# A change to a kernel

A Trainium2 kernel in raw Bass. Each change is traced through the code before it is run; then its result is given, and at the end why.

## The inputs

From the reference program:

~~~python
kernel_name = 'mk_xattn_ffn_d2_seqx_r8_94d4c2'
~~~

The reference program's inputs, by name, type and shape:

~~~text
x: float32 [4, 256, 256]
ctx_2048: float32 [4, 256, 256]
mask_BxSxS2_ff0: float32 [4, 256, 256]
L0_ffn_w_gate_up: float32 [2048, 256]
L0_ffn_w_proj: float32 [256, 1024]
L1_xattn_wq: float32 [256, 256]
L1_xattn_bq: float32 [256]
L1_xattn_wk: float32 [256, 256]
L1_xattn_bk: float32 [256]
L1_xattn_wv: float32 [256, 256]
L1_xattn_bv: float32 [256]
L1_xattn_wo: float32 [256, 256]
L1_xattn_bo: float32 [256]
L1_ffn_ln_w: float32 [256]
L1_ffn_ff_ln_w: float32 [256]
L1_ffn_wq: float32 [256, 2048]
L1_ffn_wk: float32 [256, 512]
L1_ffn_wv: float32 [256, 512]
L1_ffn_wo: float32 [2048, 256]
L1_ffn_wg: float32 [256, 16]
L1_ffn_w1: float32 [16, 256, 256]
L1_ffn_w3: float32 [16, 256, 256]
L1_ffn_w2: float32 [16, 256, 256]
~~~

## The kernel

This version passes the check below. Parts that the changes do not touch are left out, as marked.

~~~python
import concourse.bass as bass
from concourse import mybir
from contextlib import ExitStack
F32 = mybir.dt.float32
F16 = mybir.dt.float16
BF16 = mybir.dt.bfloat16
I32 = mybir.dt.int32
U16 = mybir.dt.uint16
ALU = mybir.AluOpType
ACT = mybir.ActivationFunctionType
AX = mybir.AxisListType
P = 128
B, S, D = 4, 256, 256
TOKENS = B * S
T = TOKENS // P
KB = D // P
TB = S // P
CHUNK = 512
CHUNKS = TOKENS // CHUNK
TC = CHUNK // P
LN_EPS = 1e-5
FP8_MAX = 448.0
FP8_LEAST_NORMAL = 2.0 ** -6
FP8_ROUND = 1.5 * 2.0 ** 20
INT_ROUND = 1.5 * 2.0 ** 23
ACT_EPS, W_EPS = 1e-4, 1e-6
Q8_EPS = 1e-8
H0 = 1024
J0 = H0 // P
U0 = CHUNKS * J0
FFN_EPS = 1.1920928955078125e-07
PIECES = 3
SUMS = PIECES * 4
XH, XD = 16, 16
SLOT = 32
XG = XH * SLOT // P
XU = XG * TB
NH, NG, HD = 32, 8, 64
GH = NH // NG
AU = NG * TB
QF = NH * HD
OB = QF // P
NE = 16
TOP_K = 4
WS = 64.0
NEG = -1e30
ARENA = 32768
def build(nc, a, out):
    top = ExitStack()
    with top:
        def sb(name, shape, dt):
            return top.enter_context(nc.sbuf_tensor(name, shape, dt))
        def sem(name):
            return top.enter_context(nc.semaphore(name))
# ... lines 55 to 136 left out
        cq = c0([B, KB, S], BF16)
        w32 = c0([PIECES, 2048], F32)
        w_bf = c0([PIECES, 2048], BF16)
        w_abs = c0([PIECES, 2048], BF16)
        w_sc = c0([PIECES, 2048], BF16)
        c_scaled, c_tmp = (t.rearrange("p b k (m n) -> p (b k m) n", m=2)
                           for t in (carver(at, at + 2048)([B, KB, S], F32) for at in (20480, 22528)))
        h_hi, h_lo = ([c0([J0, CHUNK], F16), t[:, :, :].rearrange("p t d -> p (t d)").bitcast(F16)
                       .rearrange("p (j n) -> p j n", j=J0)] for t in (work, work2))
        h_sq = c0([2, CHUNK], F32)
        w_sg = c0([PIECES, 2048], BF16)
        silu0 = c0([2, CHUNK], F32)
        h0 = carver(0, 4096)([J0, CHUNK], F32)
        wq_hi = carver(14336, 16384)([KB, QF], F16)
        wq_lo = carver(16384, 18432)([KB, QF], F16)
# ... lines 152 to 155 left out
        wkv_lo = ckv([2, KB, NG * HD], F16)
        stage = carver(5120, 9216)([2, 2048], F32)
        c1 = carver(0, 4096)
        qy = c1([XG, S], F32)
# ... lines 160 to 209 left out
        ps = top.enter_context(nc.psum_tensor("ps", [P, 8, 512], F32))[:, :, :]
# ... lines 211 to 217 left out
        ctx_loaded = sem("ctx_loaded")
        w0_loaded = [sem(f"w0_loaded{i}") for i in range(PIECES)]
        xw_loaded = sem("xw_loaded")
        vec_step = sem("vec_step")
# ... lines 222 to 247 left out
        w0_signed = sem("w0_signed")
        w0_ready = sem("w0_ready")
        src_ready = sem("src_ready")
        blocks_transposed = sem("blocks_transposed")
# ... lines 252 to 268 left out
        stage_loaded = [sem(f"stage_loaded{i}") for i in range(2)]
        fw_hi_ready = sem("fw_hi_ready")
        fw_ready = sem("fw_ready")
        bq4_ready = sem("bq4_ready")
# ... lines 273 to 311 left out
        a_pt = sem("a_pt")
        a_pt2 = sem("a_pt2")
        a_o = sem("a_o")
        a_rec = sem("a_rec")
        a_o_read = sem("a_o_read")
        ot_transposed = sem("ot_transposed")
        ot_hi_ready = sem("ot_hi_ready")
        ot_ready = sem("ot_ready")
        wo_out = sem("wo_out")
        x4_added = sem("x4_added")
        logits_out = sem("logits_out")
        logits_shifted = sem("logits_shifted")
        logits_exp = sem("logits_exp")
        e_loaded = [sem(f"e_loaded{i}") for i in range(2)]
        e_hi_ready = sem("e_hi_ready")
        e_ready = sem("e_ready")
        m_hidden = sem("m_hidden")
        m_silu = sem("m_silu")
        m_act = sem("m_act")
        m_act_hi = sem("m_act_hi")
        m_split = sem("m_split")
        m_out = sem("m_out")
        m_added = sem("m_added")
        stored = sem("stored")
        block = top.enter_context(nc.Block())
        FW = 5
        FW_DMAS = [1, 1, 2, 1, 1]
        FW_AT = [4, 6, 8, 10, 12]
        def bank_like(bank, dst):
            if len(dst.shape) == 2:
                return ps[:, bank, :]
            return ps[:, bank, :].rearrange("p (k d) -> p k d", k=KB)
        def turn_bank(n):
            return (6, 7, 0, 1, 2, 3, 4, 5, 6, 7, 2, 3)[n]
        def heads_bank(bank):
            return ps_h[:, bank, :].rearrange("p (h q) -> p h q", q=P)
        def stage_parts(a, i):
            st = stage[:, i % 2, :]
            if i < 2:
                return [(st, a["wq"].rearrange("(k p) h -> k p h", p=P)[i])]
            if i == 2:
                halves = st.rearrange("p (w k h) -> p w k h", w=2, k=KB)
                return [(halves[:, j, :, :], a[n].rearrange("(k p) h -> p k h", p=P)) for j, n in enumerate(("wk", "wv"))]
            o = (i - 3) * (OB // 2)
            return [(st.rearrange("p (o d) -> p o d", d=D),
                     a["wo"].rearrange("(o p) d -> p o d", p=P)[:, o:o + OB // 2, :])]
        def stage_target(i, hi):
            if i < 2:
                return (wq_hi if hi else wq_lo)[:, i, :]
            if i == 2:
                return (wkv_hi if hi else wkv_lo).rearrange("p w k h -> p (w k h)")
            o = (i - 3) * (OB // 2)
            return (wo_hi if hi else wo_lo)[:, o:o + OB // 2, :].rearrange("p o d -> p (o d)")
        def stage_wait(eng, i):
            eng.wait_ge(stage_loaded[i % 2], 16 * sum(FW_DMAS[i % 2:i + 1:2]))
        def load_expert(sp, a, e, slot):
            for j, name in enumerate(("w1", "w3", "w2")):
                sp.dma_start(e32[slot][:, j, :].rearrange("p (k h) -> p k h", k=KB),
                             a[name].rearrange("e (k p) h -> e p k h", p=P)[e]).then_inc(e_loaded[slot], 16)
        @block.sync
        def _(sp):
# ... lines 373 to 376 left out
            for i in range(2):
                sp.dma_start(w32[:, i, :], a["w_gate_up_t"].rearrange("(k p) h -> k p h", p=P)[i])\
                    .then_inc(w0_loaded[i], 16)
            sp.dma_start(w32[:, 2, :].rearrange("p (j d) -> p j d", j=J0),
                         a["w_proj_t"].rearrange("(j p) d -> p j d", p=P)).then_inc(w0_loaded[2], 16)
            consts = [(ones_col, "ones_col"), (neg_dup, "neg_dup"), (bq, "bq"), (bk, "bk"), (ln_w, "ln_w"), (ff_ln_w, "ff_ln_w")]
# ... lines 383 to 394 left out
            for i in range(FW):
                if i == 0:
                    sp.wait_ge(w0_cast, 2 * PIECES)
                if i >= 2:
                    sp.wait_ge(fw_ready, i - 1)
# ... lines 400 to 415 left out
        CONSTS = 12 * 16
        @block.gpsimd
        def _(pool):
            steps = 0
            def link(ins):
                nonlocal steps
                steps += 1
                ins.then_inc(pool_step, 1)
                pool.wait_ge(pool_step, steps)
            link(nc.gpsimd.memset(half_neg[:, :], -0.5))
            pool.wait_ge(mats_loaded, 48)
            for dst, src in ((group_ones, group_ones32), (ident_bf, ident), (ident_h, ident), (causal, causal32)):
                nc.gpsimd.tensor_copy(dst[:, :], src[:, :]).then_inc(const_cast, 1)
            def root_layernorm(n):
                pool.wait_ge(stats_ready, n + 1)
                link(nc.gpsimd.tensor_scalar(shifted[:, :], meanvar[:, :, 1], LN_EPS, 0.0, ALU.add, ALU.add))
                nc.gpsimd.tensor_tensor(rstd[:, :], shifted[:, :], half_neg[:, :], ALU.pow)\
                    .then_inc(rstd_ready, 1)
            root_layernorm(0)
            pool.wait_ge(ctx_amax_part, 1)
            nc.gpsimd.partition_all_reduce(wamax[:, :], wamax[:, :], P, bass.bass_isa.ReduceOp.max)\
                .then_inc(ctx_amax_all, 1)
            def signed_scale(i):
                pool.wait_ge(w0_clipped, i + 1)
                nc.gpsimd.tensor_tensor(w_sg[:, i, :], w_sg[:, i, :], w_sc[:, i, :], ALU.mult).then_inc(w0_signed, 1)
            signed_scale(0)
            signed_scale(1)
            for t in range(T):
                pool.wait_ge(fp8_scaled, t + 1)
                nc.gpsimd.tensor_tensor(x[:, t, :], x[:, t, :], work[:, t, :], ALU.add).then_inc(fp8_added, 1)
            root_layernorm(1)
            pool.wait_ge(cq_rounded, 1)
            link(nc.gpsimd.tensor_scalar(c_tmp, ctx_b, WS, 1.0, ALU.mult, ALU.mult))
            pool.wait_ge(ct_hi_ready, 1)
            nc.gpsimd.tensor_tensor(ct_lo[:, :, :, :].rearrange("p b k (m n) -> p (b k m) n", m=2), c_tmp,
                                    ct_hi[:, :, :, :].rearrange("p b k (m n) -> p (b k m) n", m=2), ALU.subtract)\
                .then_inc(ct_ready, 1)
            signed_scale(2)
            for u in range(U0):
                c, j = u // J0, u % J0
                pool.wait_ge(h0_hi_ready, u + 1)
                nc.gpsimd.tensor_tensor(h_lo[c][:, j, :], h0[:, j, :], h_hi[c][:, j, :], ALU.subtract)\
                    .then_inc(h0_split, 1)
                if u == J0 + 1 or u == U0 - 1:
                    n = 0 if u < U0 - 1 else 1
                    pool.wait_ge(ms0_ready, n + 1)
                    nc.gpsimd.tensor_tensor(inv0, ms0, half_neg[:, 0:TC], ALU.pow).then_inc(inv0_ready, 1)
            root_layernorm(2)
            pool.wait_ge(const_loaded, CONSTS)
            nc.gpsimd.tensor_scalar(bq4[:, :], bq[:, :], 0.25, 1.0, ALU.mult, ALU.mult).then_inc(bq4_ready, 1)
            with pool.Fori(0, B) as b:
                pool.wait_ge(x_scores, b * XU)
                for g in range(XG):
                    pool.wait_ge(xk_y, b * XG + g + 1)
                    nc.gpsimd.tensor_tensor(kl[:, g, :], ky[:, g, :], kh[:, g, :], ALU.subtract).then_inc(xk_ready, 1)
            root_layernorm(3)
            def root_rms(n):
                pool.wait_ge(stats_ready, n)
                link(nc.gpsimd.tensor_tensor(shifted[:, :], meanvar[:, :, 0], meanvar[:, :, 0], ALU.mult))
                link(nc.gpsimd.tensor_tensor(shifted[:, :], shifted[:, :], meanvar[:, :, 1], ALU.add))
                link(nc.gpsimd.tensor_scalar(shifted[:, :], shifted[:, :], LN_EPS, 0.0, ALU.add, ALU.add))
                nc.gpsimd.tensor_tensor(rstd2[:, :], shifted[:, :], half_neg[:, :], ALU.pow)\
                    .then_inc(rstd_ready, 1)
            pool.wait_ge(rstd_ready, 4)
            link(nc.gpsimd.tensor_tensor(shifted[:, :], rstd[:, :], rstd[:, :], ALU.mult))
            link(nc.gpsimd.tensor_tensor(shifted[:, :], shifted[:, :], meanvar[:, :, 1], ALU.mult))
            link(nc.gpsimd.tensor_scalar(shifted[:, :], shifted[:, :], LN_EPS, 0.0, ALU.add, ALU.add))
            nc.gpsimd.tensor_tensor(rstd2[:, :], shifted[:, :], half_neg[:, :], ALU.pow).then_inc(rstd_ready, 1)
            with pool.Fori(0, B) as b:
                for t in range(TB):
                    for c in range(5):
                        n = t * 5 + c
                        buf = n % 2
                        pool.wait_ge(tok_hi, b * 10 + n + 1)
                        y = yb[:, buf, :].rearrange("p (h d) -> p h d", d=HD)
                        if c:
                            last = nc.gpsimd.tensor_tensor(q2[t][:, c * 8 - 8:c * 8, 1, :], y,
                                                           q2[t][:, c * 8 - 8:c * 8, 0, :], ALU.subtract)
                        else:
                            nc.gpsimd.tensor_tensor(kb2[t][:, :, 0, :], y, ka[t][:, :, 0, :], ALU.subtract)
                            last = nc.gpsimd.tensor_tensor(kb2[t][:, :, 1, :], y, ka[t][:, :, 1, :], ALU.subtract)
                        last.then_inc(tok_split, 1)
            root_rms(5)
            with pool.Fori(0, NE // 2) as i:
                for n in range(4):
                    pool.wait_ge(m_act_hi, (4 * i + n) * 2 + 2)
                    nc.gpsimd.tensor_tensor(act_lo[:, n % 2, :, :], act32[:, n % 2, :, :], act_hi[:, n % 2, :, :],
                                            ALU.subtract).then_inc(m_split, 1)
        @block.scalar
        def _(act):
            def expert_hi_now(slot):
                nc.scalar.activation(e_hi[:, slot, :, :, :].rearrange("p w k h -> p (w k h)"),
                                     e32[slot].rearrange("p w h -> p (w h)"), ACT.Copy, scale=WS)\
                    .then_inc(e_hi_ready, 1)
            for i in range(PIECES):
                act.wait_ge(w0_loaded[i], 16)
                nc.scalar.activation(w_abs[:, i, :], w32[:, i, :], ACT.Abs).then_inc(w0_cast, 1)
                nc.scalar.activation(w_bf[:, i, :], w32[:, i, :], ACT.Copy).then_inc(w0_cast, 1)
            def group_means(i):
                act.wait_ge(w0_sums, i + 1)
                nc.scalar.activation(w_sc[:, i // 4, (i % 4) * 512:(i % 4) * 512 + 512], ps[:, 4 + i % 4, :],
                                     ACT.Copy, scale=1.0 / 64).then_inc(w0_scale, 1)
            for i in range(8):
                group_means(i)
            act.wait_ge(ctx_scale_set, 1)
            for n in range(16):
                nc.scalar.activation(c_scaled[:, n, :], ctx_b[:, n, :], ACT.Copy, scale=wrecip[:, n:n + 1])\
                    .then_inc(ctx_scaled, 1)
            for i in range(8, SUMS):
                group_means(i)
            for k in range(KB):
                act.wait_ge(q_transposed, k + 1)
                nc.scalar.activation(q_t[:, k, :], ps_bf[:, k, :], ACT.Copy).then_inc(qt_ready, 1)
            nc.scalar.activation(ct_hi[:, :, :, :], ctx32, ACT.Copy, scale=WS).then_inc(ct_hi_ready, 1)
            act.wait_ge(fp8_scale_set, 1)
            for t in range(T):
                act.wait_ge(fp8_product, t + 1)
                for m in range(2):
                    nc.scalar.activation(work[:, t, m * P:(m + 1) * P], ps[:, (t % 4) * 2, m * P:(m + 1) * P],
                                         ACT.Copy, scale=fp8_scale[:, t, 0, m:m + 1]).then_inc(fp8_first, 1)
            def split_hi(m, scale):
                for c in range(CHUNKS):
                    for k in range(KB):
                        act.wait_ge(blocks_transposed, 4 * m + c * KB + k + 1)
                        nc.scalar.activation(xt_hi[:, k, c * CHUNK:(c + 1) * CHUNK], ps[:, c * KB + k, :],
                                             ACT.Identity, scale=1.0 if scale is None else scale[:, k:k + 1])\
                            .then_inc(xt_hi_ready, 1)
            split_hi(0, None)
            def h0_hi(u):
                act.wait_ge(h0_ready, u + 1)
                nc.scalar.activation(h_hi[u // J0][:, u % J0, :], h0[:, u % J0, :], ACT.Copy).then_inc(h0_hi_ready, 1)
                if u >= 2:
                    act.wait_ge(ms_out, u - 1)
                nc.scalar.activation(h_sq[:, u % 2, :], h0[:, u % J0, :], ACT.Square).then_inc(h0_squared, 1)
            for u in range(U0):
                act.wait_ge(gate_up, u + 1)
                if u >= 2:
                    act.wait_ge(h0_ready, u - 1)
                nc.scalar.activation(silu0[:, u % 2, :], ps[:, (u % 2) * 2, :], ACT.Silu).then_inc(silu0_ready, 1)
                if u:
                    h0_hi(u - 1)
                if u in FW_AT:
                    i = FW_AT.index(u)
                    act.wait_ge(w0_ready, PIECES)
                    stage_wait(act, i)
                    nc.scalar.activation(stage_target(i, True), stage[:, i % 2, :], ACT.Copy, scale=WS)\
                        .then_inc(fw_hi_ready, 1)
            h0_hi(U0 - 1)
            act.wait_ge(xw_loaded, 64)
            for i, (dst, src) in enumerate(((xwk_hi, xwk), (xwv_hi, xwv))):
                nc.scalar.activation(dst[:, :, :], src[:, :, :], ACT.Copy, scale=WS).then_inc(xw_hi_ready, 1)
            for i, dst in enumerate((xwq_hi[:, 0, :], xwq_hi[:, 1, :], xwo_hi[:, :, :])):
                act.wait_ge(x8w_transposed, i + 1)
                nc.scalar.activation(dst, bank_like(4 + i, dst), ACT.Copy, scale=WS).then_inc(xw_hi_ready, 1)
            act.wait_ge(const_loaded, CONSTS)
            nc.scalar.activation(wg_hi[:, :, :], wg[:, :, :], ACT.Copy, scale=WS).then_inc(xw_hi_ready, 1)
            split_hi(1, None)
            act.wait_ge(bq4_ready, 1)
            def cross_hi(b, dst, bank, projected, bias, scale, signal):
                for g in range(XG):
                    act.wait_ge(projected, b * XG + g // 2 * 2 + 2)
                    nc.scalar.activation(dst[:, g, :], ps[:, bank + g // 2, (g % 2) * S:(g % 2) * S + S], ACT.Identity,
                                         bias=bias[:, g:g + 1], scale=scale).then_inc(signal, 1)
            def cross_q(b):
                cross_hi(b, qh, 0, xq_proj, bq4, 0.25 / WS, xq_h)
            def cross_k(b):
                cross_hi(b, kh, 2, xk_proj, bk, 1.0 / (WS * WS), xk_h)
            def exponentials(b, i):
                n = b * XU + i
                act.wait_ge(x_max, n + 1)
                if i >= 2 or not isinstance(b, int) or b:
                    act.wait_ge(x_pt_trans, n - 1)
                for h in range(4):
                    nc.scalar.activation(xp[:, i % 2, h, :], masked[:, i % 2, h, :], ACT.Exp,
                                         bias=xnm[:, i % 4, h:h + 1]).then_inc(x_exp, 1)
            def cross_attend(b, more):
                def pt_second(u):
                    n = b * XU + u
                    act.wait_ge(x_pt_trans, n + 1)
                    if u >= 2:
                        act.wait_ge(x_o, n - 1)
                    nc.scalar.activation(xpt[:, u % 2, 1, :], ps[:, 5, :], ACT.Copy).then_inc(x_pt2, 1)
                def output(u):
                    act.wait_ge(x_o, b * XU + u + 1)
                    nc.scalar.activation(xot[:, u % TB, u // TB, :], ps[:, 6 + u % 2, 0:P], ACT.Copy)\
                        .then_inc(x_o_read, 1)
                for i in range(2, XU + 4):
# ... lines 603 to 619 left out
            with act.Fori(0, B - 1) as b:
                cross_attend(b, True)
            cross_attend(B - 1, False)
            split_hi(2, None)
            split_hi(3, ln_w)
            def token_hi(b, n):
                t, c = n // 6, n % 6
                if c == 5:
                    act.wait_ge(proj, b * 12 + n + 1)
                    nc.scalar.activation(av[:, t, :], ps[:, c, :], ACT.Copy, scale=1.0 / WS).then_inc(v_ready, 1)
                    return
                m = t * 5 + c
                act.wait_ge(roped, b * 10 + m + 1)
                y = yb[:, m % 2, :].rearrange("p (h d) -> p h d", d=HD)
                if c:
                    last = nc.scalar.activation(q2[t][:, c * 8 - 8:c * 8, 0, :], y, ACT.Copy)
                else:
                    last = nc.scalar.activation(ka[t][:, :, :, :], y.unsqueeze(2).broadcast_to([P, NG, 2, HD]), ACT.Copy)
                last.then_inc(tok_hi, 1)
            def turned_tokens(b):
                for n in (0, 3, 6, 9):
                    t, i = n // 6, n % 6
                    act.wait_ge(tok_transposed, b * 12 + n + 1)
                    dst = qt[:, i * 8 - 16:i * 8 - 8, t * P:(t + 1) * P] if i else kat[:, :, t * P:(t + 1) * P]
                    nc.scalar.activation(dst, heads_bank(turn_bank(n)), ACT.Copy).then_inc(qt_act, 1)
            def attend(b, more):
                def pt_second(u):
                    act.wait_ge(a_pt_trans, b * AU + u + 1)
                    if u >= 2:
                        act.wait_ge(a_o, b * AU + u - 1)
                    nc.scalar.activation(apt[:, u % 2, 1, :], ps[:, 5, :], ACT.Copy).then_inc(a_pt2, 1)
                for u in range(AU):
                    n = b * AU + u
                    L = (u % 2 + 1) * P
# ... lines 654 to 658 left out
                    for i in range(GH):
                        nc.scalar.activation(ap_[:, u % 2, i, 0:L], ps[:, (u % 2) * 2 + i // 2, (i % 2) * S:(i % 2) * S + L],
                                             ACT.Exp, bias=anm[:, u % 4, i:i + 1], scale=1.0 / 8,
                                             accum_out=asum[:, u % 4, i:i + 1]).then_inc(a_exp, 1)
                if more:
# ... lines 664 to 667 left out
                for n in range(8):
                    t, i = n // 4, n % 4
                    act.wait_ge(ot_transposed, b * 8 + n + 1)
                    nc.scalar.activation(ot_hi[t][:, i * 4:i * 4 + 4, :].rearrange("p o q -> p (o q)"),
                                         ps[:, 4 + n % 4, :], ACT.Copy).then_inc(ot_hi_ready, 1)
                if more:
                    for n in range(2, 12):
# ... lines 675 to 679 left out
            with act.Fori(0, B - 1) as b:
                attend(b, True)
            attend(B - 1, False)
            act.wait_ge(e_loaded[0], 48)
# ... lines 684 to 688 left out
            def expert_hi(i, slot):
                act.wait_ge(e_loaded[slot], 48 * (i + 1))
                act.wait_ge(m_out, (4 * i - 2 + 2 * slot) * TC)
                expert_hi_now(slot)
            def act_units(i, last):
                for n in range(4):
                    for h in range(2):
                        act.wait_ge(m_hidden, (4 * i + n) * 2 + h + 1)
                        nc.scalar.activation(sg[:, h, :], ps[:, 2 * h, :], ACT.Silu, scale=1.0 / WS).then_inc(m_silu, 1)
                    for h in range(2):
                        act.wait_ge(m_act, (4 * i + n) * 2 + h + 1)
                        nc.scalar.activation(act_hi[:, n % 2, h, :], act32[:, n % 2, h, :], ACT.Copy)\
                            .then_inc(m_act_hi, 1)
                    if n == 0:
# ... lines 703 to 705 left out
            def first_second_expert():
                act.wait_ge(e_loaded[1], 48)
                expert_hi_now(1)
            act_units(0, False)
            with act.Fori(1, NE // 2 - 1) as i:
                act_units(i, False)
            act_units(NE // 2 - 1, True)
        @block.vector
        def _(vec):
            steps = 0
            def link(ins):
                nonlocal steps
                steps += 1
                ins.then_inc(vec_step, 1)
                vec.wait_ge(vec_step, steps)
            def expert_lo(i, slot):
                vec.wait_ge(e_hi_ready, 2 * i + slot + 1)
                nc.vector.scalar_tensor_tensor(e_lo[:, slot, :, :, :].rearrange("p w k h -> p (w k h)"),
                                               e32[slot].rearrange("p w h -> p (w h)"), WS,
                                               e_hi[:, slot, :, :, :].rearrange("p w k h -> p (w k h)"),
                                               ALU.mult, ALU.subtract).then_inc(e_ready, 1)
            def stat(t, src):
                nc.vector.bn_stats(stats[:, t, :], src[:, t, :]).then_inc(stat_made, 1)
            def aggregate(n):
                vec.wait_ge(stat_made, (n + 1) * T)
                for t in range(T):
                    last = nc.vector.bn_aggr(meanvar[:, t, :], stats[:, t, :])
                last.then_inc(stats_ready, 1)
            def layernorm(n, signal=None, meanwhile=None):
                aggregate(n)
                if meanwhile:
                    meanwhile()
                vec.wait_ge(rstd_ready, n + 1)
                for t in range(T):
                    last = nc.vector.tensor_scalar(xn[:, t, :], x[:, t, :], meanvar[:, t, 0:1], rstd[:, t:t + 1],
                                                   ALU.subtract, ALU.mult)
                if signal is None:
                    link(last)
                else:
                    last.then_inc(signal, 1)
            def rms_scale(n):
                vec.wait_ge(rstd_ready, n + 1)
                for t in range(T):
                    last = nc.vector.tensor_scalar(work[:, t, :], xn[:, t, :], rstd2[:, t:t + 1], None, ALU.mult)
                last.then_inc(src_ready, 1)
            def q8(src, dst, rows, am, rc, d, signal):
                link(nc.vector.tensor_reduce(am[:, 0:rows], src[:, :, :], AX.X, ALU.max, apply_absolute_value=True))
                link(nc.vector.tensor_scalar(d[:, 0:rows], am[:, 0:rows], 1.0 / 127, Q8_EPS, ALU.mult, ALU.max))
                link(nc.vector.reciprocal(rc[:, 0:rows], d[:, 0:rows]))
                for r in range(rows):
                    last = nc.vector.tensor_scalar(dst[:, r, :], src[:, r, :], rc[:, r:r + 1], 127.0, ALU.mult, ALU.min)
                link(last)
                for r in range(rows):
                    last = nc.vector.tensor_scalar(dst[:, r, :], dst[:, r, :], -127.0, INT_ROUND, ALU.max, ALU.add)
                link(last)
                for r in range(rows):
                    last = nc.vector.tensor_scalar(dst[:, r, :], dst[:, r, :], INT_ROUND, d[:, r:r + 1],
                                                   ALU.subtract, ALU.mult)
                last.then_inc(signal, 1)
            def fp8_round(v, tmp, q):
                return [
                    lambda: nc.vector.tensor_scalar(tmp.bitcast(I32), v.bitcast(I32), 0x7F800000, None,
                                                    ALU.bitwise_and),
                    lambda: nc.vector.tensor_scalar(tmp, tmp, FP8_LEAST_NORMAL, FP8_ROUND, ALU.max, ALU.mult),
                    lambda: nc.vector.tensor_tensor(v, v, tmp, ALU.add),
                    lambda: nc.vector.tensor_tensor(q, v, tmp, ALU.subtract),
                ]
            def fp8_scales(am, rc, d, eps, signal=None):
                link(nc.vector.tensor_scalar(am[:, :], am[:, :], eps, None, ALU.max))
                link(nc.vector.reciprocal(rc[:, :], am[:, :]))
                nc.vector.tensor_scalar(d[:, :], am[:, :], 1.0 / FP8_MAX, None, ALU.mult)
                scaled = nc.vector.tensor_scalar(rc[:, :], rc[:, :], FP8_MAX, None, ALU.mult)
                if signal:
                    scaled.then_inc(signal, 1)
                    vec.wait_ge(signal, 1)
                else:
                    link(scaled)
            def clip_scale(i):
                vec.wait_ge(w0_scale, 4 * i + 4)
                nc.vector.tensor_scalar(w_sg[:, i, :].bitcast(U16), w_bf[:, i, :].bitcast(U16), 0x8000, 0x3F80,
                                        ALU.bitwise_and, ALU.bitwise_or)
                nc.vector.tensor_scalar(w_sc[:, i, :], w_sc[:, i, :], 1e-8, None, ALU.max).then_inc(w0_clipped, 1)
            def ternary(i):
                w, wa, sc, sg = w_bf[:, i, :], w_abs[:, i, :], w_sc[:, i, :], w_sg[:, i, :]
                vec.wait_ge(w0_clipped, i + 1)
                link(nc.vector.scalar_tensor_tensor(wa, sc, 257.0 / 512, wa, ALU.mult, ALU.is_lt))
                vec.wait_ge(w0_signed, i + 1)
                link(nc.vector.tensor_tensor(sg, sg, wa, ALU.mult))
                link(nc.vector.tensor_tensor(wa, sg, w, ALU.subtract))
                nc.vector.tensor_tensor(w, w, wa, ALU.add).then_inc(w0_ready, 1)
            def context_amax():
                vec.wait_ge(ctx_loaded, 16)
                nc.vector.tensor_reduce(wamax[:, :], ctx_b, AX.X, ALU.max, apply_absolute_value=True)\
                    .then_inc(ctx_amax_part, 1)
            vec.wait_ge(x_loaded, 16)
            for t in range(T):
                stat(t, x)
            layernorm(0, None, context_amax)
            blocks = xn[:, :, :].rearrange("p t (k n) -> p (t k) n", k=KB)
            wk_b = work[:, :, :].rearrange("p t (k n) -> p (t k) n", k=KB)
            wk2_b = work2[:, :, :].rearrange("p t (k n) -> p (t k) n", k=KB)
            q_b = q_tok.rearrange("p t (k n) -> p (t k) n", k=KB)
            link(nc.vector.tensor_reduce(amax[:, :], blocks, AX.X, ALU.max, apply_absolute_value=True))
            fp8_scales(amax, recip, dq, ACT_EPS)
            vec.wait_ge(ctx_amax_all, 1)
            fp8_scales(wamax, wrecip, wdq, W_EPS, ctx_scale_set)
            link(nc.vector.tensor_tensor(wk_b, blocks, recip[:, :].unsqueeze(2).broadcast_to([P, 16, P]), ALU.mult))
            steps_q = fp8_round(wk_b, wk2_b, q_b)
            for s in steps_q[:-1]:
                link(s())
            steps_q[-1]().then_inc(q_rounded, 1)
            clip_scale(0)
            clip_scale(1)
            vec.wait_ge(ctx_scaled, 16)
            steps_q = fp8_round(c_scaled, c_tmp, cq.rearrange("p b k (m n) -> p (b k m) n", m=2))
            for s in steps_q[:-1]:
                link(s())
            steps_q[-1]().then_inc(cq_rounded, 1)
# ... lines 824 to 828 left out
                    wdq[:, b * KB * 2:(b + 1) * KB * 2].rearrange("p (k m) -> p k m", k=KB).unsqueeze(1)
                    .broadcast_to([P, TB, KB, 2]), ALU.mult)
            last.then_inc(fp8_scale_set, 1)
            for t in range(T):
                vec.wait_ge(fp8_product, t + 1)
                vec.wait_ge(fp8_first, 2 * t + 2)
                for m in range(2):
                    xs = work[:, t, m * P:(m + 1) * P]
                    last = nc.vector.scalar_tensor_tensor(xs, ps[:, (t % 4) * 2 + 1, m * P:(m + 1) * P],
                                                          fp8_scale[:, t, 1, m:m + 1], xs, ALU.mult, ALU.add)
                last.then_inc(fp8_scaled, 1)
            for t in range(T):
                vec.wait_ge(fp8_added, t + 1)
                stat(t, x)
            def split_lo(m, scale):
                for c in range(CHUNKS):
                    for k in range(KB):
                        vec.wait_ge(xt_hi_ready, 4 * m + c * KB + k + 1)
                        cols = slice(c * CHUNK, (c + 1) * CHUNK)
                        nc.vector.scalar_tensor_tensor(
                            xt_lo[:, k, cols], ps[:, c * KB + k, :],
                            1.0 if scale is None else scale[:, k:k + 1], xt_hi[:, k, cols],
                            ALU.mult, ALU.subtract).then_inc(xt_ready, 1)
            layernorm(1, src_ready, lambda: ternary(0))
            ternary(1)
            split_lo(0, None)
            clip_scale(2)
            def add_ffn0(c):
                for m in range(2):
                    vec.wait_ge(ffn0_out, c * TC + 2 * m + 2)
                    for t in (2 * m, 2 * m + 1):
                        xs = x[:, c * TC + t, :]
                        last = nc.vector.scalar_tensor_tensor(xs, ps[:, 4 + m, (t % 2) * D:(t % 2) * D + D],
                                                              inv0[:, t:t + 1], xs, ALU.mult, ALU.add)
                last.then_inc(ffn0_added, 1)
                vec.wait_ge(ffn0_added, c + 1)
                for t in range(TC):
                    stat(c * TC + t, x)
            def mean_square(c):
                vec.wait_ge(ms_out, (c + 1) * J0)
                nc.vector.tensor_scalar(ms0, ps[:, 6 + c, 0:TC], 1.0 / H0, FFN_EPS, ALU.mult, ALU.add)\
                    .then_inc(ms0_ready, 1)
                vec.wait_ge(inv0_ready, c + 1)
            for u in range(U0):
                c, j = u // J0, u % J0
                vec.wait_ge(silu0_ready, u + 1)
                if u == 0:
                    vec.wait_ge(ct_ready, 1)
                if u >= J0:
                    vec.wait_ge(h0_split, u - J0 + 1)
                    vec.wait_ge(h0_squared, u - J0 + 1)
                nc.vector.tensor_tensor(h0[:, j, :], ps[:, (u % 2) * 2 + 1, :], silu0[:, u % 2, :], ALU.mult)\
                    .then_inc(h0_ready, 1)
                if u in FW_AT:
                    i = FW_AT.index(u)
                    vec.wait_ge(fw_hi_ready, i + 1)
                    nc.vector.scalar_tensor_tensor(stage_target(i, False), stage[:, i % 2, :], WS,
                                                   stage_target(i, True), ALU.mult, ALU.subtract).then_inc(fw_ready, 1)
                if u == 1:
                    ternary(2)
                if u == J0 + 3:
                    mean_square(0)
                    add_ffn0(0)
            vec.wait_ge(xw_loaded, 64)
            q8(x8w, x8w, XG + KB, wamax, wrecip, wdq, x8w_quantised)
            for i, (hi, lo, src) in enumerate(((xwk_hi, xwk_lo, xwk), (xwv_hi, xwv_lo, xwv))):
                vec.wait_ge(xw_hi_ready, i + 1)
                flat = "p k h -> p (k h)"
                nc.vector.scalar_tensor_tensor(lo[:, :, :].rearrange(flat), src[:, :, :].rearrange(flat), WS,
                                               hi[:, :, :].rearrange(flat), ALU.mult, ALU.subtract).then_inc(xw_ready, 1)
            nc.vector.memset(xv[:, :, :, XD:SLOT], 1.0).then_inc(x_normed, 1)
            mean_square(1)
            add_ffn0(1)
            vec.wait_ge(ffn0_added, CHUNKS)
            def small_weights_lo():
                for i, (hi, lo) in enumerate(((xwq_hi[:, 0, :], xwq_lo[:, 0, :]), (xwq_hi[:, 1, :], xwq_lo[:, 1, :]),
                                              (xwo_hi[:, :, :], xwo_lo[:, :, :]))):
                    vec.wait_ge(xw_hi_ready, 3 + i)
                    nc.vector.scalar_tensor_tensor(lo, bank_like(4 + i, lo), WS, hi, ALU.mult, ALU.subtract)\
                        .then_inc(xw_ready, 1)
                vec.wait_ge(xw_hi_ready, 6)
                nc.vector.scalar_tensor_tensor(wg_lo[:, :, :], wg[:, :, :], WS, wg_hi[:, :, :], ALU.mult, ALU.subtract)\
                    .then_inc(xw_ready, 1)
            layernorm(2, None, small_weights_lo)
            q8(xn, work, T, amax, recip, dq, src_ready)
            split_lo(1, None)
            def cross_whole(b, dst, bank, upper, bias, scale, signal):
                for g in range(XG):
                    vec.wait_ge(upper, b * XG + g // 2 * 2 + 2)
                    nc.vector.tensor_scalar(dst[:, g, :], ps[:, bank + g // 2, (g % 2) * S:(g % 2) * S + S],
                                            scale, bias[:, g:g + 1], ALU.mult, ALU.add).then_inc(signal, 1)
            def cross_q(b):
                cross_whole(b, qy, 0, xq_h, bq4, 0.25 / WS, xq_y)
                vec.wait_ge(xq_y, (b + 1) * XG)
                for g in range(XG):
                    nc.vector.scalar_tensor_tensor(qs[:, g, :], qh[:, g, :], neg_dup[:, 0:1], qy[:, g, :],
                                                   ALU.mult, ALU.add).then_inc(xq_ready, 1)
            def cross_k(b):
                cross_whole(b, ky, 2, xk_h, bk, 1.0 / (WS * WS), xk_y)
            def cross_v(b):
                vec.wait_ge(xv_proj, b * TB + TB)
                for k in range(TB):
                    nc.vector.scalar_tensor_tensor(
                        xv[:, k, :, 0:XD], ps[:, 6, k * D:(k + 1) * D].rearrange("p (h d) -> p h d", d=XD),
                        1.0 / (WS * WS), bv[:, :].rearrange("p (h d) -> p h d", d=XD), ALU.mult, ALU.add)\
                        .then_inc(xv_ready, 1)
            def mask_and_max(b, i):
# ... lines 936 to 947 left out
                vec.wait_ge(x_masked, n + 1)
                nc.vector.tensor_scalar(xnm[:, i % 4, :], xmax[:, i % 4, :], -1.0, None, ALU.mult).then_inc(x_max, 1)
            def cross_attend(b, more):
                for i in range(2, XU + 2):
# ... lines 952 to 979 left out
            with vec.Fori(0, B - 1) as b:
                cross_attend(b, True)
            cross_attend(B - 1, False)
            vec.wait_ge(x_normed, T + 1)
            q8(work, work, T, amax, recip, dq, src_ready)
            link(nc.vector.tensor_tensor(x[:, :, :], x[:, :, :], bo[:, :].unsqueeze(1).broadcast_to([P, T, D]), ALU.add))
            split_lo(2, None)
            for t in range(T):
                vec.wait_ge(xo_out, t + 1)
                nc.vector.scalar_tensor_tensor(x[:, t, :], ps[:, 4 + t % 4, 0:D], 1.0 / WS, x[:, t, :],
                                               ALU.mult, ALU.add).then_inc(xo_added, 1)
                if t:
# ... lines 992 to 1016 left out
            def score_max(b, i):
                n = b * AU + i
                L = (i % 2 + 1) * P
                sp_ = (i % 2) * 2
                vec.wait_ge(a_scores, n + 1)
                scores = ps[:, sp_:sp_ + 2, :].rearrange("p m (h l) -> p m h l", l=S)[:, :, :, 0:L]
                nc.vector.tensor_reduce(amx[:, i % 4, :].rearrange("p (m h) -> p m h", m=2), scores,
                                        AX.X, ALU.max).then_inc(a_mx, 1)
                vec.wait_ge(a_mx, n + 1)
                nc.vector.tensor_scalar(anm[:, i % 4, :], amx[:, i % 4, :], -1.0 / 8, None, ALU.mult)\
                    .then_inc(a_max, 1)
            def turned_tokens(b):
                for n in (1, 2, 4, 5, 7, 8, 10, 11):
                    if n == 10:
                        score_max(b, 0)
                    t, i = n // 6, n % 6
                    vec.wait_ge(tok_transposed, b * 12 + n + 1)
                    dst = qt[:, i * 8 - 16:i * 8 - 8, t * P:(t + 1) * P] if i > 1 else kbt[:, :, t * P:(t + 1) * P]
                    nc.vector.tensor_copy(dst, heads_bank(turn_bank(n))).then_inc(qt_vec, 1)
            def attend(b, more):
# ... lines 1037 to 1072 left out
                for t in range(TB):
                    vec.wait_ge(wo_out, b * TB + t + 1)
                    nc.vector.scalar_tensor_tensor(xn[:, b * TB + t, :], ps[:, 6 + t, 0:D], 1.0 / WS, xn[:, b * TB + t, :],
                                                   ALU.mult, ALU.add).then_inc(x4_added, 1)
                    vec.wait_ge(x4_added, b * TB + t + 1)
# ... lines 1078 to 1086 left out
            with vec.Fori(0, B - 1) as b:
                attend(b, True)
            attend(B - 1, False)
            vec.wait_ge(x4_added, T)
# ... lines 1091 to 1094 left out
            vec.wait_ge(logits_out, 1)
            link(nc.vector.tensor_scalar(logits, ps[:, 4, 0:T * NE].rearrange("p (t e) -> p t e", e=NE), 1.0 / WS, None,
                                         ALU.mult))
            rival = logits.unsqueeze(2).broadcast_to([P, T, NE, NE])
# ... lines 1099 to 1104 left out
            def ties():
                link(nc.vector.tensor_tensor(equal, equal, below[:, :, :].unsqueeze(1).broadcast_to([P, T, NE, NE]),
                                             ALU.mult))
            def gates():
                link(nc.vector.tensor_tensor(above, above, equal, ALU.add))
                link(nc.vector.tensor_reduce(rank, above, AX.X, ALU.add))
                link(nc.vector.tensor_scalar(rank, rank, TOP_K - 0.5, None, ALU.is_lt))
                vec.wait_ge(logits_exp, 1)
                link(nc.vector.tensor_tensor(expw, expw, rank, ALU.mult))
                link(nc.vector.tensor_reduce(wsum, expw, AX.X, ALU.add))
                link(nc.vector.reciprocal(wsum, wsum))
                link(nc.vector.tensor_scalar(wsum, wsum, 1.0 / WS, None, ALU.mult))
                link(nc.vector.tensor_tensor(gate[:, :, :], expw, wsum.unsqueeze(2).broadcast_to([P, T, NE]), ALU.mult))
            def add_expert(i, n):
                slot, c = n // 2, n % 2
                for t in range(TC):
                    if t % 2 == 0:
                        vec.wait_ge(m_out, (4 * i + n) * TC + t + 2)
                    xs = x[:, c * TC + t, :]
                    nc.vector.scalar_tensor_tensor(
                        xs, ps[:, 4 + (n % 2) * 2 + t // 2, (t % 2) * D:(t % 2) * D + D],
                        gate[:, c * TC + t, bass.ds(2 * i + slot, 1)], xs, ALU.mult, ALU.add).then_inc(m_added, 1)
# ... lines 1127 to 1151 left out
        def _(pe):
# ... lines 1153 to 1155 left out
            for i in range(SUMS):
# ... lines 1157 to 1160 left out
                mm(ps[:, 4 + i % 4, :], group_ones[:, :], w_abs[:, i // 4, (i % 4) * 512:(i % 4) * 512 + 512],
                   start=True, stop=True).then_inc(w0_sums, 1)
            pe.wait_ge(q_rounded, 1)
            for k in range(KB):
# ... lines 1165 to 1178 left out
            def transpose_tokens(m, src):
                pe.wait_ge(src_ready, m + 1)
                for c in range(CHUNKS):
                    for k in range(KB):
                        for t in range(TC):
                            last = nc.tensor.transpose(ps[:, c * KB + k, t * P:(t + 1) * P],
                                                       src[:, c * TC + t, k * P:(k + 1) * P], ident[:, :])
                        last.then_inc(blocks_transposed, 1)
            pe.wait_ge(fp8_scaled, T)
            transpose_tokens(0, xn)
            pe.wait_ge(w0_ready, 2)
            pe.wait_ge(xt_ready, 4)
            pe.wait_ge(const_loaded, CONSTS)
# ... lines 1192 to 1204 left out
            def sum_squares(u):
                c, j = u // J0, u % J0
                pe.wait_ge(h0_squared, u + 1)
                for t in range(TC):
                    last = mm(ps[:, 6 + c, t:t + 1], h_sq[:, u % 2, t * P:(t + 1) * P], ones_col[:, :],
                              start=(j == 0 and t == 0), stop=(j == J0 - 1 and t == TC - 1))
                last.then_inc(ms_out, 1)
            def ffn0_down(c):
                pe.wait_ge(w0_ready, PIECES)
                if c:
                    pe.wait_ge(ffn0_added, c)
                pe.wait_ge(h0_split, (c + 1) * J0)
                for t in range(TC):
                    n = 0
# ... lines 1219 to 1245 left out
            def products(dst, pairs):
                n = 0
                for (ah, al), (bh, bl) in pairs:
                    for l, r in ((ah, bh), (ah, bl), (al, bh)):
                        last = mm(dst, l, r, start=(n == 0), stop=(n == 3 * len(pairs) - 1))
                        n += 1
                return last
# ... lines 1253 to 1255 left out
            def project_q(b):
                tok = bass.ds(b * S, S)
                for g in range(XG):
                    slots = slice(g * P, (g + 1) * P)
                    products(ps[:, g // 2, (g % 2) * S:(g % 2) * S + S],
                             [((xwq_hi[:, k, slots], xwq_lo[:, k, slots]), (xt_hi[:, k, tok], xt_lo[:, k, tok]))
                              for k in range(KB)]).then_inc(xq_proj, 1)
            def project_k(b):
                for g in range(XG):
                    slots = slice(g * P, (g + 1) * P)
                    products(ps[:, 2 + g // 2, (g % 2) * S:(g % 2) * S + S],
                             [((xwk_hi[:, k, slots], xwk_lo[:, k, slots]), (ct_hi[:, b, k, :], ct_lo[:, b, k, :]))
                              for k in range(KB)]).then_inc(xk_proj, 1)
            def project_v(b):
                for t in range(TB):
                    rows = slice(t * P, (t + 1) * P)
                    products(ps[:, 6, t * D:(t + 1) * D],
                             [((ct_hi[:, b, k, rows], ct_lo[:, b, k, rows]), (xwv_hi[:, k, :], xwv_lo[:, k, :]))
                              for k in range(KB)]).then_inc(xv_proj, 1)
# ... lines 1275 to 1374 left out
            def a_score(b, u):
                n, g, t = b * AU + u, u // TB, u % TB
                L = (t + 1) * P
                if u >= 2:
                    pe.wait_ge(a_exp, GH * (n - 1))
                for h in range(GH):
                    q = qt[:, g * GH + h, t * P:(t + 1) * P]
                    bank, at = (u % 2) * 2 + h // 2, (h % 2) * S
                    mm(ps[:, bank, at:at + L], q, kat[:, g, 0:L], start=True, stop=False)
                    mm(ps[:, bank, at + t * P:at + L], ident_bf[:, :], causal[:, :], start=False, stop=False)
                    last = mm(ps[:, bank, at:at + L], q, kbt[:, g, 0:L], start=False, stop=True)
                last.then_inc(a_scores, 1)
# ... lines 1387 to 1410 left out
                def a_turn(u):
                    n, t = b * AU + u, u % TB
                    pe.wait_ge(a_exp, GH * n + GH)
                    if u:
                        pe.wait_ge(a_pt, n)
                    if t and u > 1:
                        pe.wait_ge(a_pt2, b * (AU // 2) + u // 2)
                    for k in range(t + 1):
                        for h in range(GH):
                            last = nc.tensor.transpose(ps[:, 4 + k, h * P:(h + 1) * P],
                                                       ap_[:, u % 2, h, k * P:(k + 1) * P], ident[:, :])
                    last.then_inc(a_pt_trans, 1)
                def a_values(u):
                    n, g, t = b * AU + u, u // TB, u % TB
                    pe.wait_ge(a_pt, n + 1)
                    if t:
                        pe.wait_ge(a_pt2, (n + 1) // 2 if isinstance(b, int) else b * (AU // 2) + u // 2 + 1)
                    if u >= 2:
                        pe.wait_ge(a_o_read, n - 1)
                    for h in range(GH):
                        for k in range(t + 1):
                            last = mm(ps[:, 6 + u % 2, h * HD:(h + 1) * HD], apt[:, u % 2, k, h * P:(h + 1) * P],
                                      av[:, k, g * HD:(g + 1) * HD], start=(k == 0), stop=(k == t))
                    last.then_inc(a_o, 1)
# ... lines 1435 to 1498 left out
            def down(i, n, first):
                slot, unit = n // 2, 4 * i + n
                pe.wait_ge(m_split, unit + 1)
                if not first or n >= 2:
                    pe.wait_ge(m_added, (unit - 1) * TC)
                for t in range(TC):
                    rows = slice(t * P, (t + 1) * P)
                    products(ps[:, 4 + (n % 2) * 2 + t // 2, (t % 2) * D:(t % 2) * D + D],
                             [((act_hi[:, n % 2, k, rows], act_lo[:, n % 2, k, rows]),
                               (e_hi[:, slot, 2, k, :], e_lo[:, slot, 2, k, :])) for k in range(KB)]).then_inc(m_out, 1)
            def pe_units(i, first):
                for n in range(4):
                    hidden(i, n, first)
                    if n:
                        down(i, n - 1, first)
                    elif not first:
                        down(i - 1, 3, False)
# ... lines 1516 to 1557 left out
def kernel(**inputs):
# ... lines 1559 to 1564 left out
    aps = {n: nc.dram_tensor(n + "_dram", v.shape, _mybir.dt.from_np(v.dtype), kind="ExternalInput").ap()
           for n, v in arrays.items()}
    out = nc.dram_tensor("out_dram", (TOKENS, D), F32, kind="ExternalOutput").ap()
# ... lines 1568 to 1571 left out
~~~

## The check

Each version is built for the chip and then run in the instruction-level simulator with its race detector on. The run must end, and the outputs must be finite and agree with the reference within bounds. A version can fail by a data race, a semaphore race, a deadlock, NaN or inf, wrong values, a read of memory that it has not written, or a refusal by the build. The simulator fills memory that was never written with NaN and refuses most reads of bytes that still belong to an earlier tile.

## Change 1, to the kernel above

~~~diff
--- before.py
+++ after.py
@@ -336,7 +336,7 @@
         block = top.enter_context(nc.Block())
         FW = 5
         FW_DMAS = [1, 1, 2, 1, 1]
-        FW_AT = [4, 6, 8, 10, 12]
+        FW_AT = [5, 8, 11, 13, 15]
         def bank_like(bank, dst):
             if len(dst.shape) == 2:
                 return ps[:, bank, :]
@@ -456,6 +456,12 @@
                 pool.wait_ge(h0_hi_ready, u + 1)
                 nc.gpsimd.tensor_tensor(h_lo[c][:, j, :], h0[:, j, :], h_hi[c][:, j, :], ALU.subtract)\
                     .then_inc(h0_split, 1)
+                if u in FW_AT:
+                    i = FW_AT.index(u)
+                    pool.wait_ge(w0_ready, PIECES)
+                    stage_wait(pool, i)
+                    nc.gpsimd.tensor_scalar(stage_target(i, True), stage[:, i % 2, :], WS, 1.0, ALU.mult, ALU.mult)\
+                        .then_inc(fw_hi_ready, 1)
                 if u == J0 + 1 or u == U0 - 1:
                     n = 0 if u < U0 - 1 else 1
                     pool.wait_ge(ms0_ready, n + 1)
@@ -554,12 +560,6 @@
                 nc.scalar.activation(silu0[:, u % 2, :], ps[:, (u % 2) * 2, :], ACT.Silu).then_inc(silu0_ready, 1)
                 if u:
                     h0_hi(u - 1)
-                if u in FW_AT:
-                    i = FW_AT.index(u)
-                    act.wait_ge(w0_ready, PIECES)
-                    stage_wait(act, i)
-                    nc.scalar.activation(stage_target(i, True), stage[:, i % 2, :], ACT.Copy, scale=WS)\
-                        .then_inc(fw_hi_ready, 1)
             h0_hi(U0 - 1)
             act.wait_ge(xw_loaded, 64)
             for i, (dst, src) in enumerate(((xwk_hi, xwk), (xwv_hi, xwv))):
@@ -785,14 +785,20 @@
                 nc.vector.tensor_scalar(w_sg[:, i, :].bitcast(U16), w_bf[:, i, :].bitcast(U16), 0x8000, 0x3F80,
                                         ALU.bitwise_and, ALU.bitwise_or)
                 nc.vector.tensor_scalar(w_sc[:, i, :], w_sc[:, i, :], 1e-8, None, ALU.max).then_inc(w0_clipped, 1)
-            def ternary(i):
+            def ternary_steps(i):
                 w, wa, sc, sg = w_bf[:, i, :], w_abs[:, i, :], w_sc[:, i, :], w_sg[:, i, :]
                 vec.wait_ge(w0_clipped, i + 1)
                 link(nc.vector.scalar_tensor_tensor(wa, sc, 257.0 / 512, wa, ALU.mult, ALU.is_lt))
+                yield
                 vec.wait_ge(w0_signed, i + 1)
                 link(nc.vector.tensor_tensor(sg, sg, wa, ALU.mult))
+                yield
                 link(nc.vector.tensor_tensor(wa, sg, w, ALU.subtract))
+                yield
                 nc.vector.tensor_tensor(w, w, wa, ALU.add).then_inc(w0_ready, 1)
+            def ternary(i):
+                for _ in ternary_steps(i):
+                    pass
             def context_amax():
                 vec.wait_ge(ctx_loaded, 16)
                 nc.vector.tensor_reduce(wamax[:, :], ctx_b, AX.X, ALU.max, apply_absolute_value=True)\
@@ -853,6 +859,7 @@
             ternary(1)
             split_lo(0, None)
             clip_scale(2)
+            projection_steps = ternary_steps(2)
             def add_ffn0(c):
                 for m in range(2):
                     vec.wait_ge(ffn0_out, c * TC + 2 * m + 2)
@@ -884,8 +891,8 @@
                     vec.wait_ge(fw_hi_ready, i + 1)
                     nc.vector.scalar_tensor_tensor(stage_target(i, False), stage[:, i % 2, :], WS,
                                                    stage_target(i, True), ALU.mult, ALU.subtract).then_inc(fw_ready, 1)
-                if u == 1:
-                    ternary(2)
+                if u < 4:
+                    next(projection_steps, None)
                 if u == J0 + 3:
                     mean_square(0)
                     add_ffn0(0)
~~~

### Trace

1. The diff, hunk by hunk.
 - Hunk 1: `FW_AT` goes from `[4, 6, 8, 10, 12]` to `[5, 8, 11, 13, 15]`. It is read by every engine loop that tests `u in FW_AT`.
 - Hunk 2: in the gpsimd loop over `u`, a block after the `h_lo` subtract waits `w0_ready`, `stage_loaded[i % 2]`, reads `stage[:, i % 2, :]`, writes `stage_target(i, True)` and increments `fw_hi_ready`.
 - Hunk 3: the same block leaves the scalar loop, with its two waits.
 - Hunk 4: `ternary` becomes a generator `ternary_steps`, with a wrapper that drains it.
 - Hunk 5: `projection_steps = ternary_steps(2)` is created after `clip_scale(2)`.
 - Hunk 6: `if u == 1: ternary(2)` becomes `if u < 4: next(projection_steps, None)`.

2. Constants for the traces: `J0 = H0 // P` = 1024 // 128 = 8, `CHUNKS` = 1024 // 512 = 2, `U0` = 16. So `J0 + 1` = 9, `J0 + 3` = 11, `U0 - 1` = 15. `FW_AT.index` maps 5, 8, 11, 13, 15 to i = 0 to 4, so `FW = 5` stages still all occur within u = 0 to 15.

3. The generator first. A body with three `yield`s needs four `next` calls. At u = 0 the compare `is_lt` is issued; at u = 1 the wait on `w0_signed` and the sign product; at u = 2 the subtract; at u = 3 the add with `.then_inc(w0_ready, 1)`, after which the default `None` absorbs StopIteration. Creation alone emits nothing. Does any link get out of step? `link` counts at emission and the emission order is the queue order, so `vec_step` stays consistent. `w0_ready` therefore reaches 3 after the vector's u = 3.

4. Could delaying `w0_ready` = 3 to u = 3 block the vector itself? The vector at u = 0 to 3 waits `silu0_ready` and, at u = 0, `ct_ready`. At u = 1 it waits `w0_signed` 3, made by `signed_scale(2)` on gpsimd, which stands before the gpsimd `u` loop and waits only `w0_clipped` 3, made by `clip_scale(2)` earlier on the vector. None of these needs `w0_ready` 3. The first new consumer on gpsimd is at u = 5. This part closes.

5. Operand legality of the new instruction. `nc.gpsimd.tensor_scalar` reads F32 `stage` in SBUF and writes F16 in SBUF; no PSUM operand appears, which is what the Trainium skill's PSUM page demands of GpSimd. Two immediates with `ALU.mult, ALU.mult` match the form already used for `bq4`. The value is `stage * WS`, the same scaling the scalar Copy had, rounded to F16. The target views match `stage[:, i % 2, :]` at 2048 elements: `wq_hi[:, i, :]` is QF = 2048, `wkv_hi` is 2 * 2 * 512 = 2048, and half of `wo_hi` is 8 * 256 = 2048.

6. Bytes and their writers. The read of `stage` is guarded by `stage_wait(pool, i)`: with `FW_DMAS = [1, 1, 2, 1, 1]`, slot 0 asks 16, 48, 64 for i = 0, 2, 4, and slot 1 asks 16, 32 for i = 1, 3. These counts do not depend on the engine. The refill on sync waits `fw_ready, i - 1`, made by the vector's low-half instruction, which itself waits `fw_hi_ready, i + 1`, so the gpsimd read precedes the refill. Earlier tenants of the target regions are partly in left-out carving lines; the retained `w0_ready` wait is the printed guard.

7. First trip, u = 5, i = 0. The vector writes `h0[:, 5, :]`, increments `h0_ready` to 6, then waits `fw_hi_ready` 1. Gpsimd at u = 5 needs `h0_hi_ready` 6. That comes from `h0_hi(5)`, issued in the scalar's u = 6 trip after `Silu` of unit 6, which needs `gate_up` 7 and `h0_ready` 5. Does the vector's stall starve the scalar? `h0_ready` is already 6, so both `h0_ready` 5 and the 6 that `h0_hi(5)` asks are met. `gate_up` comes from lines left out on the tensor engine, so only the printed part is claimed: nothing printed here closes a cycle. Then the gpsimd conversion takes `fw_hi_ready` to 1.

8. Second trip, u = 8, i = 1. The vector asks `h0_split` 1 and `h0_squared` 1, both long met, writes `h0[:, 0, :]`, then waits `fw_hi_ready` 2. Gpsimd at u = 8 needs `h0_hi_ready` 9, from the scalar's u = 9 trip, needing `h0_ready` 8 and 9; the vector has posted 9. Gpsimd then takes `fw_hi_ready` to 2. No printed cycle again.

9. Gpsimd at u = 9. `9 in FW_AT` is false, so no conversion. But `u == J0 + 1` holds: `pool.wait_ge(ms0_ready, n + 1)` with n = 0 asks `ms0_ready` 1. Who posts it? Only `mean_square`, on the vector, and its first call stands under `if u == J0 + 3:`, so at the vector's u = 11.

10. Vector at u = 11, in program order: wait `silu0_ready` 12, `h0_split` 4, `h0_squared` 4, write `h0[:, 3, :]`, post `h0_ready` 12. Then `if u in FW_AT`: 11 is there, i = 2, so `vec.wait_ge(fw_hi_ready, i + 1)` asks 3. Only below that comes `mean_square(0)` with `.then_inc(ms0_ready, 1)`.

11. Is there another source for `fw_hi_ready` 3? The scalar block is removed by hunk 3; the remaining increment is the gpsimd one, posted at u = 5, 8, 11. The third needs gpsimd to reach u = 11, but it is held at u = 9 with the count at 2. Gpsimd waits for `ms0_ready` from the vector; the vector waits for `fw_hi_ready` 3 from gpsimd. The cycle has two printed waits and neither engine can skip ahead, since each stream carries its wait in program order.

12. Did the scalar version avoid this on its own lines? There the third conversion was on the scalar at u = 8, which never waits `ms0_ready`, so the vector reached `mean_square(0)`. Moving the conversion behind gpsimd's own u = 9 wait is what creates the loop.

13. Remaining places. Stages i = 3 and 4 at u = 13 and 15 are never reached. At u = 15 gpsimd's conversion stands before its second `ms0_ready` wait, and the vector's `mean_square(1)` follows the loop, so that order alone would be harmless.

14. Weighing. The generator and operand forms hold; the stage ordering holds on printed lines. The gpsimd u = 9 against vector u = 11 cycle is independent of timing and met on every schedule. An unseen region overlap could be reported earlier as a race, but nothing printed shows one. The forecast is a deadlock.

Verdict before the run: it deadlocks (chance of passing: 2 in 100).

### Result

The version deadlocked.

~~~text
DeadlockException: Deadlock detected!
simulate(): machine quiescent with 47 timeline(s) still parked — deadlock:
  core 0 I-1682: parked on SemWait { wait: SyncWait { sync_type: semaphore, id: 159, ant_name: Some("fw_hi_ready"), wait_mode: sem_ge_imm, wait_value: Some(3), wait_reg: None }, receive_overhead_ns: 7 }
  core 0 I-214: parked on SemWait { wait: SyncWait { sync_type: semaphore, id: 150, ant_name: Some("ms0_ready"), wait_mode: sem_ge_imm, wait_value: Some(1), wait_reg: None }, receive_overhead_ns: 35 }
  core 0 I-3721: parked on SemWait { wait: SyncWait { sync_type: semaphore, id: 144, ant_name: Some("h0_ready"), wait_mode: sem_ge_imm, wait_value: Some(13), wait_reg: None }, receive_overhead_ns: 29 }
[cut]
~~~

## Trying a fix

Steps 9 to 11 found this cycle. I-1682 is the vector's wait for `fw_hi_ready` 3; I-214 is gpsimd's for `ms0_ready` 1. I-3721, at `h0_ready` 13, follows; the rest is cut. The third stage must follow `mean_square(0)`, so its entry moves to 12.

~~~diff
--- before.py
+++ after.py
@@ -337,5 +337,5 @@
         FW = 5
         FW_DMAS = [1, 1, 2, 1, 1]
-        FW_AT = [5, 8, 11, 13, 15]
+        FW_AT = [5, 8, 12, 13, 15]
         def bank_like(bank, dst):
             if len(dst.shape) == 2:
~~~

At u = 11 the vector now reaches `mean_square(0)` with only two conversions required, so gpsimd passes u = 9. At u = 12 the vector has posted `h0_ready` 13 before it waits, which lets the scalar engine supply `h0_hi_ready` 13. Five distinct entries remain, and conversions 3 and 4 use different stage slots. The remaining risk is a tensor or sync order, or a region overlap, in left-out lines; it appears small. Chance of passing: 88 in 100.

The patched version passed the check.

The pass confirms that the cycle is gone in the simulator with stages at u = 12, 13 and 15; the patched version was not run on a chip. The patch cures the fault. The conversions stay on gpsimd, and only the third stage's place at u = 11 is given up. The "must" in the cause is too strict. With gpsimd's wait left at u = 9, entry 10 or 11 puts the third conversion behind it while the vector needs that conversion before `mean_square(0)`; entry 9 would also avoid this cycle, since the conversion stands above the wait in that trip. Moving gpsimd's wait to `u == J0 + 3` would break the cycle with the entry at 11 for the same reason. Neither was run, and both also rest on the tensor engine's left-out lines.

## Why change 1 failed

The rule is in the code: a wait holds back everything after it in its engine's stream, here both the third conversion and the call that would have freed it. Before the change the third conversion ran on the scalar at u = 8, with no printed `ms0_ready` wait, and the vector had no stage at u = 11. A chip would hang too (not run): the Trainium skill's page on debugging hangs lists unsatisfiable semaphore waits as a cause.

The trace in hindsight. The forecast was right, and steps 9 to 11 decided it. Step 7 left the tensor engine's `gate_up` to lines that are not printed, and step 6 left the earlier tenants of the target bytes to left-out carving lines. The vector's arrival at its third stage wait settles that the first two conversions did complete. The patched version's pass settles the rest for the simulator: the generator, the new gpsimd operands and the later stages hold there, with the third stage at u = 12.

To carry over. When work that posts a semaphore moves to another engine's loop, list the waits already in that loop ahead of each post, and check that the engine consuming the post does not produce what those waits need only after consuming it.
